# An adaLN-modulated causal attention and SiLU-gated feed-forward block

A Trainium2 kernel in raw Bass, and a series of changes to it. Each change is traced through the code, then its result is given.

The first block loads the inputs and computes the modulation, the scales and the normalised activations, which are kept as fp16 high and low parts so that three matmul passes stand in for one fp32 product. The attention block runs five engine programs, each with batch 0 unrolled and a `Fori` over batches 1 to 7, sixteen heads per batch. The tensor engine issues scores, transposed scores, context products and projections into eight PSUM banks. The vector engine takes maxima, rotations, context results and most low parts, the scalar engine exponentials and fp16 high parts, and gpsimd masks, the low parts of the probabilities and rotation sums. Counting semaphores order every shared buffer across the engines, and most per-head buffers have two alternating slots; a last block runs the gated feed-forward part.

## The inputs

The reference program's inputs, by name, type and shape:

~~~text
L0_attn_x: float32 [8, 512, 256]
L0_attn_wqkv: float32 [256, 3072]
L0_attn_wo: float32 [1024, 256]
L0_ffn_Wg: float32 [8, 256, 1024]
L0_ffn_Wu: float32 [8, 256, 1024]
L0_ffn_Wd: float32 [8, 1024, 256]
L0_c: float32 [8, 256]
L0_wmod: float32 [256, 1536]
~~~

## The kernel

This version passes the check below. Parts that the changes do not touch are left out, as marked.

~~~python
import concourse.bass as bass
from concourse import mybir
from contextlib import ExitStack
F32 = mybir.dt.float32
F16 = mybir.dt.float16
I32 = mybir.dt.int32
ACT = mybir.ActivationFunctionType
ALU = mybir.AluOpType
AX = mybir.AxisListType
P = 128
B = 8
S = 512
C = 256
H = 16
D = 64
E = 8
F = 1024
KC = C // P
TT = S // P
G = 4
HG = H // G
CC = H * D // P
FC = F // P
EPS = 1e-5
TINY = 1e-30
EXPONENT = 0x7F800000
H_SCALE = 2.0 ** 13
W_SCALE = 2.0 ** 9
O_SCALE = 2.0 ** 14
QK_SHIFT = 2.0 ** -17
V_SHIFT = 2.0 ** -13
MAX_UNIT = 2.0 ** 15
LOGIT_SCALE = (1.0 / 8.0) / (H_SCALE * W_SCALE * QK_SHIFT) ** 2
ATTN_UNSCALE = 1.0 / (H_SCALE * W_SCALE * V_SHIFT * O_SCALE)
SILU_UNSCALE = 1.0 / (H_SCALE * W_SCALE)
MID_SHIFT = 2.0 ** -19
DOWN_UNSCALE = 1.0 / (H_SCALE * W_SCALE * MID_SHIFT * O_SCALE)
LOG_EXP_SET = 6
WOFF = [0, 512, 896, 1152]
PW = 1280
MASKED = -2.0 ** 15
def flat(ap):
    return ap.rearrange("p a n -> p (a n)")
def three_passes(nc, out, stationary, moving, first, last):
    s, m = stationary, moving
    nc.tensor.matmul(out, s[0], m[0], start=first, stop=False)
    nc.tensor.matmul(out, s[0], m[1], start=False, stop=False)
    return nc.tensor.matmul(out, s[1], m[0], start=False, stop=last)
def normalise_chunk(nc, dve, tiles, ps, which, b, k, n, h32_done, hhi_done, hlo_done):
    hT_hi, hT_lo, h32, ln_mul, ln_add = tiles
    hi = flat(hT_hi[:, bass.ds(b, 1), k, :])
    lo = flat(hT_lo[:, bass.ds(b, 1), k, :])
    nc.vector.tensor_scalar(h32[:, k], ps, ln_mul[:, which, k, bass.ds(b, 1)], ln_add[:, which, k, bass.ds(b, 1)],
                            ALU.mult, ALU.add).then_inc(h32_done, 1)
    dve.wait_ge(h32_done, n + 1)
    nc.vector.tensor_copy(hi, h32[:, k]).then_inc(hhi_done, 1)
    dve.wait_ge(hhi_done, n + 1)
    nc.vector.tensor_tensor(lo, h32[:, k], hi, ALU.subtract).then_inc(hlo_done, 1)
def adaln_block_kernel(nc, x, wqkv, wo, wg, wu, wd, cT, wmod, cosT, sinT, out, x1_dram, rows_dram):
    ctx = ExitStack()
    with ctx:
        def sb(stack, name, shape, dt=F32):
            return stack.enter_context(nc.sbuf_tensor(name, shape, dt))
        def sem(stack, name):
            return stack.enter_context(nc.semaphore(name))
        bank = [ctx.enter_context(nc.psum_tensor(f"bank{i}", [P, 512], F32)) for i in range(8)]
# ... lines 67 to 71 left out
        gate = sb(ctx, "gate", [P, 2, KC, B])
        pow2 = sb(ctx, "pow2", [P, 4])
        ipow2 = sb(ctx, "ipow2", [P, 4])
        logit_scale = sb(ctx, "logit_scale", [P, 1])
        ph2sq = sb(ctx, "ph2sq", [P, 1])
        ident32 = sb(ctx, "ident32", [P, P])
        neg_half = sb(ctx, "neg_half", [P, 4 * B])
        xhat = sb(ctx, "xhat", [P, TT, C])
        mean_var = sb(ctx, "mean_var", [P, TT * B, 2])
        var_eps = sb(ctx, "var_eps", [P, TT * B])
        rstd = sb(ctx, "rstd", [P, TT * B])
        attn = ctx.enter_context(ExitStack())
        wqkv_hi = sb(attn, "wqkv_hi", [P, KC, G, 6 * P], F16)
        wqkv_lo = sb(attn, "wqkv_lo", [P, KC, G, 6 * P], F16)
        wo_hi = sb(attn, "wo_hi", [P, CC, C], F16)
        wo_lo = sb(attn, "wo_lo", [P, CC, C], F16)
        gate_rows = sb(attn, "gate_rows", [P, B, C])
        cos_t = sb(attn, "cos_t", [P, S])
        sin_t = sb(attn, "sin_t", [P, S])
        max_mask = sb(attn, "max_mask", [P, P], F16)
        ident_unit = sb(attn, "ident_unit", [P, P], F16)
        ident16 = sb(attn, "ident16", [P, P], F16)
        ones15 = sb(attn, "ones15", [P, P], F16)
        with ExitStack() as st:
            h32 = sb(st, "h32", [P, KC, S])
            norm_tiles = (hT_hi, hT_lo, h32, ln_mul, ln_add)
            x_all = sb(st, "x_all", [P, B * TT, C])
            wqkv_f = sb(st, "wqkv_f", [P, KC * G * 6 * P])
            wo_f = sb(st, "wo_f", [P, CC * C])
            wmod_f = sb(st, "wmod_f", [P, KC, 6 * C])
            c_f = sb(st, "c_f", [P, KC, B])
            c_silu = sb(st, "c_silu", [P, KC, B])
            stats = sb(st, "stats", [P, B * TT, 6])
            one_c = sb(st, "one_c", [P, 2, KC, B])
            amax = sb(st, "amax", [P, 6])
            amax_all = sb(st, "amax_all", [P, 6])
            bound = sb(st, "bound", [P, 4])
            alpha = sb(st, "alpha", [P, 4])
            tmp = sb(st, "tmp", [P, 2, KC, B])
            tmp1 = sb(st, "tmp1", [P, 1])
            x_in, w_in, wo_in, c_in, table_in = (sem(st, n) for n in ("x_in", "w_in", "wo_in", "c_in", "table_in"))
# ... lines 113 to 119 left out
            with nc.Block() as block:
# ... lines 121 to 136 left out
                    def link(ins):
                        step[0] += 1
                        ins.then_inc(const_pool, 1)
                        pool.wait_ge(const_pool, step[0])
# ... lines 141 to 159 left out
                @block.scalar
                def _(act):
                    act.wait_ge(c_in, 32)
                    nc.scalar.activation(c_silu[:], c_f[:], ACT.Silu).then_inc(silu_done, 1)
                    act.wait_ge(alpha_done, 1)
                    act.wait_ge(w_in, 16)
                    nc.scalar.activation(flat(wqkv_hi[:].rearrange("p k g n -> p k (g n)")), wqkv_f[:], ACT.Copy,
                                         scale=alpha[:, 2:3]).then_inc(wq_hi_done, 1)
                    act.wait_ge(wo_in, 16)
                    nc.scalar.activation(flat(wo_hi[:]), wo_f[:], ACT.Copy, scale=alpha[:, 3:4]).then_inc(wo_hi_done, 1)
                    act.wait_ge(rows_full, 1)
                    for i in range(B // 2):
                        nc.scalar.activation(flat(gate_rows[:, 2 * i:2 * i + 2, :]), bank[1 + i][:], ACT.Copy)
# ... lines 173 to 198 left out
                    def link(ins):
                        step[0] += 1
                        ins.then_inc(chain, 1)
                        dve.wait_ge(chain, step[0])
# ... lines 203 to 272 left out
        with ExitStack() as st:
# ... lines 274 to 288 left out
            ctx32 = sb(st, "ctx32", [P, S])
            ctx_hi = sb(st, "ctx_hi", [P, 2, CC, S], F16)
            ctx_lo = sb(st, "ctx_lo", [P, 2, CC, S], F16)
            x1_t = sb(st, "x1_t", [P, TT, C])
            stats = sb(st, "stats_b", [P, TT, 6])
            names = """pair_full pair_free rope_mul rope_sum rope_hi rope_lo q_stacked k_stacked v_ready v_hi_done v_lo_done
                s_full max_done diag_done st_full exp_done mask_done phi_done plo_done pv_full recip_done ctx_done
                ctx_part ctx_split x_loaded gated x1_done x1_stored bn_done2 agg_done var_done2 rstd_done2 xhat_done2
                h32_done2 hhi_done2 hlo_done2 log_done""".split()
            (pair_full, pair_free, rope_mul, rope_sum, rope_hi, rope_lo, q_stacked, k_stacked, v_ready, v_hi_done, v_lo_done,
             s_full, max_done, diag_done, st_full, exp_done, mask_done, phi_done, plo_done, pv_full, recip_done, ctx_done,
             ctx_part, ctx_split, x_loaded, gated, x1_done, x1_stored, bn_done, agg_done, var_done, rstd_done, xhat_done,
             h32_done, hhi_done, hlo_done, log_done) = (sem(st, n) for n in names)
            rows_out = (sem(st, "q_rows_out"), sem(st, "k_rows_out"))
            Q, K, V = 0, 1, 2
            AHEAD = 5
            STACK = 4 * 16
            pair = (bank[6], bank[7])
            def ready(eng, s, n):
                if not isinstance(n, int) or n > 0:
                    eng.wait_ge(s, n)
            def turn(b, h):
                if isinstance(b, int) and b == 0:
                    return AHEAD + h - h // HG
                return AHEAD + 12 + 15 * (b - 1) + h
            def rope_no(b, n, what):
                return 2 * (G * b + n) + what
            def value_part(v, par, half, eo):
                tiles = v[:, par, 2 * HG * half:2 * HG * (half + 1), :].rearrange("p (j two) n -> p j two n", two=2)
                return tiles[:, :, eo, eo * D:(eo + 1) * D]
            def value_source(half, eo):
                return pair[half][:].rearrange("p (j two n) -> p j two n", two=2, n=D)[:, :, eo, :]
            with nc.Block() as block:
                @block.sync
                def _(sp):
                    x_v = x.rearrange("(n p) c -> p n c", p=P)
                    x1_v = x1_dram.rearrange("(n p) c -> p n c", p=P)
                    def stack(b, n, what):
# ... lines 327 to 329 left out
                        sp.wait_ge(rows_out[what], 16 * (G * b + n) + 16)
                        ready(sp, st_full, 3 * (H * b + HG * (n - 1)))
                        for quad in range(4):
                            half = rows_dram[what, quad % 2].rearrange("(i d) l t -> d i l t", i=HG)
# ... lines 334 to 336 left out
                            else:
                                sp.dma_start(k_stack[to, n % 2], half[:, :, quad // 2]).then_inc(k_stacked, 16)
                    def batch(b, first):
                        stack(b, 1, K)
                        stack(b, 2, Q)
                        stack(b, 2, K)
                        stack(b, 3, Q)
                        stack(b, 3, K)
                        if not first:
                            sp.wait_ge(x1_done, 2 * b)
                            sp.dma_start(x1_v[:, bass.ds((b - 1) * TT, TT), :], x1_t[:]).then_inc(x1_stored, 16)
                        stack(b, 4, Q)
                        if not first:
                            sp.wait_ge(x1_stored, 16 * b)
                            sp.wait_ge(xhat_done, b)
                        sp.dma_start(x1_t[:], x_v[:, bass.ds(b * TT, TT), :]).then_inc(x_loaded, 16)
                        stack(b, 4, K)
                        stack(b, 5, Q)
# ... lines 355 to 365 left out
                def _(pe):
                    def proj(b, n, what, t):
                        ready(pe, pair_free, t)
                        b, g = ((b + 1) % B, n - G) if n >= G else (b, n)
                        if what in (Q, K):
                            for half in range(2):
                                for k in range(KC):
                                    h = (flat(hT_hi[:, bass.ds(b, 1), k, :]), flat(hT_lo[:, bass.ds(b, 1), k, :]))
                                    cols = slice((2 * what + half) * P, (2 * what + half + 1) * P)
                                    w = (wqkv_hi[:, k, g, cols], wqkv_lo[:, k, g, cols])
                                    last = three_passes(nc, pair[half][:], w, h, k == 0, k == KC - 1)
                        else:
                            for tt in range(TT):
                                for k in range(KC):
                                    rows = slice(tt * P, (tt + 1) * P)
                                    h = (flat(hT_hi[:, bass.ds(b, 1), k, rows]), flat(hT_lo[:, bass.ds(b, 1), k, rows]))
                                    w = (wqkv_hi[:, k, g, 4 * P:], wqkv_lo[:, k, g, 4 * P:])
                                    last = three_passes(nc, pair[tt // 2][:, (tt % 2) * C:(tt % 2 + 1) * C], h, w,
                                                        k == 0, k == KC - 1)
                        last.then_inc(pair_full, 1)
                    def scores_qk(b, h, qt):
                        par, i = (h // HG) % 2, h % HG
                        if i == 0 and qt == 0:
                            pe.wait_ge(q_stacked, STACK * (G * b + h // HG + 1))
                            pe.wait_ge(k_stacked, STACK * (G * b + h // HG + 1))
                        ready(pe, max_done, TT * (H * b + h) + qt - 1)
                        nc.tensor.matmul(bank[qt % 2][:, 0:(qt + 1) * P], q_stack[:, par, i, 0, qt * P:(qt + 1) * P],
                                         k_stack[:, par, i, 0:(qt + 1) * P], start=True, stop=False)
                        nc.tensor.matmul(bank[qt % 2][:, qt * P:(qt + 1) * P], ident_unit[:], max_mask[:],
                                         start=False, stop=True).then_inc(s_full, 1)
                    def scores_kq(b, h, kt):
                        par, i = (h // HG) % 2, h % HG
                        hh = H * b + h
                        at = 2 * P if kt == 3 else 0
                        to = bank[2 + min(kt, 2)][:, at:at + S - kt * P]
                        rows = slice(kt * P, (kt + 1) * P)
                        if kt < 3:
                            ready(pe, exp_done, 3 * (hh - 1) + kt + 1)
                        if kt == 0:
                            pe.wait_ge(diag_done, hh + 1)
                        nc.tensor.matmul(to, k_stack[:, par, i, rows], q_stack[:, par, i, 0, kt * P:], start=True, stop=False)
                        nc.tensor.matmul(to, k_stack[:, par, i, rows], q_stack[:, par, i, 1, kt * P:], start=False, stop=False)
                        last = nc.tensor.matmul(to, ones15[:], neg_max[:, h % 2, kt * P:], start=False, stop=True)
                        if kt != 2:
                            last.then_inc(st_full, 1)
                    def context(b, h):
                        par, i = (h // HG) % 2, h % HG
                        hh = H * b + h
                        pe.wait_ge(plo_done, hh + 1)
                        if i == 0:
                            pe.wait_ge(v_lo_done, G * b + h // HG + 1)
                        ready(pe, ctx_done, hh)
                        for kt in range(TT):
                            cols = slice(WOFF[kt], WOFF[kt] + S - kt * P)
                            v = (v_hi[:, par, kt * HG + i, :], v_lo[:, par, kt * HG + i, :])
                            last = three_passes(nc, bank[5][:, kt * P:], v, (p_hi[:, h % 2, cols], p_lo[:, h % 2, cols]),
                                                kt == 0, kt == TT - 1)
                        last.then_inc(pv_full, 1)
                    def output(b, half, t):
                        pe.wait_ge(pair_free, t)
                        if half == 0:
                            pe.wait_ge(ctx_split, CC * b + CC)
                        for tt in (2 * half, 2 * half + 1):
                            for c in range(CC):
                                rows = slice(tt * P, (tt + 1) * P)
                                c_part = (flat(ctx_hi[:, bass.ds(b % 2, 1), c, rows]), flat(ctx_lo[:, bass.ds(b % 2, 1), c, rows]))
                                last = three_passes(nc, pair[half][:, (tt % 2) * C:(tt % 2 + 1) * C], c_part,
                                                    (wo_hi[:, c, :], wo_lo[:, c, :]), c == 0, c == CC - 1)
                        last.then_inc(pair_full, 1)
                    def transposes(b, t):
                        pe.wait_ge(xhat_done, b + 1)
                        pe.wait_ge(pair_free, t)
                        for k in range(KC):
                            for tt in range(TT):
                                last = nc.tensor.transpose(pair[k][:, tt * P:(tt + 1) * P], xhat[:, tt, k * P:(k + 1) * P], ident32[:])
                        last.then_inc(pair_full, 1)
                    def batch(b, first):
                        for h in range(H):
                            g = h // HG
                            if not first or h >= 2:
                                context(b, h - 2)
                            scores_qk(b, h + 1, 0)
                            scores_qk(b, h + 1, 1)
                            scores_kq(b, h, 0)
                            scores_qk(b, h + 1, 2)
                            scores_kq(b, h, 1)
                            scores_qk(b, h + 1, 3)
                            scores_kq(b, h, 2)
                            scores_kq(b, h, 3)
                            if h % HG < 3:
                                n, what = ((g + 1, V), (g + 2, Q), (g + 2, K))[h % HG]
                                proj(b, n, what, turn(b, h))
                            elif not first and g < 2:
                                output(b - 1, g, turn(b, h))
                            elif not first and g == 2:
                                transposes(b - 1, turn(b, h))
                    for t, (n, what) in enumerate(((0, Q), (0, K), (1, Q), (1, K), (0, V))):
                        proj(0, n, what, t)
                    for qt in range(TT):
                        scores_qk(0, 0, qt)
                    batch(0, True)
                    with pe.Fori(1, B) as b:
                        batch(b, False)
                    context(B, -2)
                    context(B, -1)
                    for half in range(2):
                        output(B - 1, half, turn(B, half))
                    transposes(B - 1, turn(B, 2))
                @block.vector
                def _(dve):
                    def maxima(b, h):
                        hh = H * b + h
                        for qt in range(TT):
                            dve.wait_ge(s_full, TT * hh + qt + 1)
                            nc.vector.tensor_reduce(row_max[:, h % 2, qt:qt + 1], bank[qt % 2][:, 0:(qt + 1) * P], AX.X,
                                                    ALU.max).then_inc(max_done, 1)
                        dve.wait_ge(max_done, TT * hh + TT)
                        for qt in range(TT):
                            last = nc.vector.tensor_scalar(neg_max[:, h % 2, qt * P:(qt + 1) * P], ident16[:],
                                                           row_max[:, h % 2, qt:qt + 1], -1.0 / MAX_UNIT, ALU.mult, ALU.mult)
                        last.then_inc(diag_done, 1)
                    def release_pair():
                        nc.vector.tensor_copy(spare[:, 0:2], ident16[:, 0:2]).then_inc(pair_free, 1)
                    def rotate(b, n, what, t):
                        r = rope_no(b, n, what)
                        dve.wait_ge(pair_full, t + 1)
                        ready(dve, rope_sum, r)
                        nc.vector.tensor_tensor(rot_part[:, 0, :], pair[0][:], cos_t[:], ALU.mult)
                        nc.vector.tensor_tensor(rot_part[:, 3, :], pair[0][:], sin_t[:], ALU.mult)
                        nc.vector.tensor_tensor(rot_part[:, 1, :], pair[1][:], sin_t[:], ALU.mult)
                        nc.vector.tensor_tensor(rot_part[:, 2, :], pair[1][:], cos_t[:], ALU.mult).then_inc(rope_mul, 1)
                        dve.wait_ge(rope_mul, r + 1)
                        release_pair()
                    def rotated_lo(b, n, what):
                        dve.wait_ge(rope_hi, rope_no(b, n, what) + 1)
                        nc.vector.tensor_tensor(qk_split[:, what, :, 1, :], rot[:], qk_split[:, what, :, 0, :],
                                                ALU.subtract).then_inc(rope_lo, 1)
                    def values_lo(b, n):
                        dve.wait_ge(v_hi_done, G * b + n + 1)
                        for half in range(2):
                            for eo in range(2):
                                to, of = (value_part(v, n % 2, half, eo) for v in (v_lo, v_hi))
                                last = nc.vector.scalar_tensor_tensor(to, value_source(half, eo), V_SHIFT, of, ALU.mult, ALU.subtract)
                        last.then_inc(v_lo_done, 1)
                        dve.wait_ge(v_lo_done, G * b + n + 1)
                        release_pair()
                    def finish_context(b, h):
                        hh = H * b + h
                        mine = slice(0, D) if h % 2 == 0 else slice(D, P)
                        dve.wait_ge(recip_done, hh + 1)
                        nc.vector.tensor_tensor(ctx32[mine, :], bank[5][mine, :], recip[mine, :], ALU.mult).then_inc(ctx_done, 1)
                        if h % 2 == 1:
                            of, c = (b, h // 2) if h >= 0 else (b - 1, h // 2 + CC)
                            hi, lo = (flat(z[:, bass.ds(of % 2, 1), c, :]) for z in (ctx_hi, ctx_lo))
                            n = CC * b + h // 2 + 1
                            dve.wait_ge(ctx_done, hh + 1)
                            nc.vector.tensor_copy(hi, ctx32[:]).then_inc(ctx_part, 1)
                            dve.wait_ge(ctx_part, n)
                            nc.vector.tensor_tensor(lo, ctx32[:], hi, ALU.subtract).then_inc(ctx_split, 1)
                    def residual(b, half, t):
                        tiles = slice(2 * half, 2 * half + 2)
                        scaled = flat(xhat[:, tiles, :])
                        dve.wait_ge(pair_full, t + 1)
                        if half == 0:
                            dve.wait_ge(x_loaded, 16 * b + 16)
                        for j in range(2):
                            last = nc.vector.tensor_tensor(xhat[:, 2 * half + j, :], pair[half][:, j * C:(j + 1) * C],
                                                           flat(gate_rows[:, bass.ds(b, 1), :]), ALU.mult)
                        last.then_inc(gated, 1)
                        dve.wait_ge(gated, 2 * b + half + 1)
                        nc.vector.tensor_tensor(flat(x1_t[:, tiles, :]), scaled, flat(x1_t[:, tiles, :]), ALU.add).then_inc(x1_done, 1)
                        release_pair()
                        dve.wait_ge(x1_done, 2 * b + half + 1)
                        for tt in (2 * half, 2 * half + 1):
                            last = nc.vector.bn_stats(stats[:, tt, :], x1_t[:, tt, :])
                        last.then_inc(bn_done, 1)
                    def statistics(b):
                        dve.wait_ge(v_ready, 2)
                        dve.wait_ge(bn_done, 2 * b + 2)
                        for tt in range(TT):
                            last = nc.vector.bn_aggr(mean_var[:, tt, :], stats[:, tt, :])
                        last.then_inc(agg_done, 1)
                        dve.wait_ge(agg_done, b + 1)
                        nc.vector.tensor_scalar(var_eps[:, 0:TT], mean_var[:, 0:TT, 1], EPS, None, ALU.add).then_inc(var_done, 1)
                    def normalise(b):
                        dve.wait_ge(rstd_done, b + 1)
                        for tt in range(TT):
                            last = nc.vector.tensor_scalar(xhat[:, tt, :], x1_t[:, tt, :], mean_var[:, tt, 0:1], rstd[:, tt:tt + 1],
                                                           ALU.subtract, ALU.mult)
                        last.then_inc(xhat_done, 1)
                    def modulate(b, t, rotations):
                        dve.wait_ge(pair_full, t + 1)
                        dve.wait_ge(rope_sum, rotations)
                        for k in range(KC):
                            normalise_chunk(nc, dve, norm_tiles, pair[k][:], 1, b, k, b * KC + k, h32_done, hhi_done, hlo_done)
                        release_pair()
                    def batch(b, first):
                        for h in range(H):
                            g = h // HG
                            maxima(b, h + 1)
                            if not first or h >= 2:
                                finish_context(b, h - 2)
                            if h % HG == 0:
                                rotated_lo(b, g + 1, K)
                                if not first and g in (1, 2):
                                    residual(b - 1, g - 1, turn(b, h - 1))
                                if not first and g == 3:
                                    modulate(b - 1, turn(b, h - 1), rope_no(b, g + 1, K) + 1)
                            elif h % HG == 1:
                                values_lo(b, g + 1)
                                if not first and g == 2:
                                    statistics(b - 1)
                            elif h % HG == 2:
                                rotate(b, g + 2, Q, turn(b, h - 1))
                                if not first and g == 2:
                                    normalise(b - 1)
                            else:
                                rotated_lo(b, g + 2, Q)
                                rotate(b, g + 2, K, turn(b, h - 1))
                    for t, (n, what) in enumerate(((0, Q), (0, K), (1, Q))):
                        rotate(0, n, what, t)
                        rotated_lo(0, n, what)
                    rotate(0, 1, K, 3)
                    dve.wait_ge(v_ready, 2)
                    values_lo(0, 0)
                    maxima(0, 0)
                    batch(0, True)
                    with dve.Fori(1, B) as b:
                        batch(b, False)
                    finish_context(B, -2)
                    finish_context(B, -1)
                    for half in range(2):
                        residual(B - 1, half, turn(B, half))
                    statistics(B - 1)
                    normalise(B - 1)
                    modulate(B - 1, turn(B, 2), rope_no(B, 1, K) + 1)
                @block.scalar
                def _(act):
                    def exponents(b, h):
                        hh = H * b + h
                        ready(act, plo_done, hh - 1)
                        for j, (bk, w, to) in enumerate(((2, 512, 0), (3, 384, 512), (4, 384, 896))):
                            act.wait_ge(st_full, 3 * hh + j + 1)
                            nc.scalar.activation(p32[:, h % 2, to:to + w], bank[bk][:, 0:w], ACT.Exp,
                                                 scale=logit_scale[:]).then_inc(exp_done, 1)
                    def probs_hi(b, h):
                        hh = H * b + h
                        act.wait_ge(mask_done, hh + 1)
                        ready(act, pv_full, hh - 1)
                        nc.scalar.activation(p_hi[:, h % 2, :], p32[:, h % 2, :], ACT.Copy).then_inc(phi_done, 1)
                    def reciprocals(b, h):
                        hh = H * b + h
                        mine, sums = (slice(0, D), slice(D, P)) if h % 2 == 0 else (slice(D, P), slice(0, D))
                        act.wait_ge(pv_full, hh + 1)
                        ready(act, ctx_done, hh - 1)
                        nc.scalar.activation(recip[mine, :], bank[5][sums, :], ACT.Ln).then_inc(log_done, 1)
                        act.wait_ge(log_done, hh + 1)
                        nc.scalar.activation(recip[mine, :], recip[mine, :], ACT.Exp, scale=-1.0).then_inc(recip_done, 1)
                    def rotated_hi(b, n, what):
                        act.wait_ge(rope_sum, rope_no(b, n, what) + 1)
                        ready(act, q_stacked if what == Q else k_stacked, STACK * (G * b + n))
                        nc.scalar.activation(qk_split[:, what, :, 0, :], rot[:], ACT.Copy).then_inc(rope_hi, 1)
                    def values_hi(b, n, t):
                        act.wait_ge(pair_full, t + 1)
                        ready(act, pv_full, H * b + HG * (n - 1))
                        for half in range(2):
                            for eo in range(2):
                                last = nc.scalar.activation(value_part(v_hi, n % 2, half, eo), value_source(half, eo), ACT.Copy,
                                                            scale=V_SHIFT)
                        last.then_inc(v_hi_done, 1)
                    def batch(b, first):
                        for h in range(H):
                            g = h // HG
                            if not first or h >= 1:
                                probs_hi(b, h - 1)
                            if h % HG == 1:
                                values_hi(b, g + 1, turn(b, h - 1))
                            elif h % HG == 3:
                                rotated_hi(b, g + 2, Q)
                            elif h % HG == 0:
                                rotated_hi(b, g + 1, K)
                            if not first or h >= 2:
                                reciprocals(b, h - 2)
                            exponents(b, h)
                    nc.scalar.add_instruction(mybir.InstLoadActFuncSet(name=nc.get_next_instruction_name(), act_func_set_id=LOG_EXP_SET,
                                                                       engine=mybir.EngineType.Activation))
                    for n, what in ((0, Q), (0, K), (1, Q)):
                        rotated_hi(0, n, what)
                    act.wait_ge(v_ready, 2)
                    values_hi(0, 0, 4)
                    batch(0, True)
                    with act.Fori(1, B) as b:
                        batch(b, False)
                    probs_hi(B, -1)
                    reciprocals(B, -2)
                    reciprocals(B, -1)
                @block.gpsimd
                def _(pool):
                    def mask(b, h):
                        hh = H * b + h
                        pool.wait_ge(exp_done, 3 * hh + 3)
                        nc.gpsimd.tensor_tensor(spare[:, 2:4], ident16[:, 0:2], ident16[:, 0:2], ALU.add)
                        for kt in range(TT):
                            part = p32[:, h % 2, WOFF[kt]:WOFF[kt] + P]
                            last = nc.gpsimd.affine_select(out=part, in_=part, pattern=[[1, P]], compare_op=ALU.is_ge, fill=0.0,
                                                           base=0, channel_multiplier=-1)
                        last.then_inc(mask_done, 1)
                    def probs_lo(b, h):
                        hh = H * b + h
                        pool.wait_ge(phi_done, hh + 1)
                        nc.gpsimd.tensor_tensor(p_lo[:, h % 2, :], p32[:, h % 2, :], p_hi[:, h % 2, :], ALU.subtract).then_inc(plo_done, 1)
                    def rotate_sum(b, n, what):
                        r = rope_no(b, n, what)
                        pool.wait_ge(rope_mul, r + 1)
                        ready(pool, rope_lo, r)
                        nc.gpsimd.tensor_tensor(rot[:, 0, :], rot_part[:, 0, :], rot_part[:, 1, :], ALU.subtract)
                        nc.gpsimd.tensor_tensor(rot[:, 1, :], rot_part[:, 2, :], rot_part[:, 3, :], ALU.add).then_inc(rope_sum, 1)
                    def batch(b, first):
                        for h in range(H):
                            g = h // HG
                            if not first or h >= 1:
                                probs_lo(b, h - 1)
                            mask(b, h)
                            if h % HG == 2:
                                rotate_sum(b, g + 2, Q)
                            elif h % HG == 3:
                                rotate_sum(b, g + 2, K)
                            if not first and h == 9:
                                pool.wait_ge(var_done, b)
                                nc.gpsimd.tensor_tensor(rstd[:, 0:TT], var_eps[:, 0:TT], neg_half[:, 0:TT], ALU.pow).then_inc(rstd_done, 1)
                    nc.gpsimd.memset(v_hi[:], 1.0).then_inc(v_ready, 1)
                    nc.gpsimd.memset(v_lo[:], 0.0).then_inc(v_ready, 1)
                    for n, what in ((0, Q), (0, K), (1, Q), (1, K)):
                        rotate_sum(0, n, what)
                    batch(0, True)
                    with pool.Fori(1, B) as b:
                        batch(b, False)
                    probs_lo(B, -1)
                    pool.wait_ge(var_done, B)
                    nc.gpsimd.tensor_tensor(rstd[:, 0:TT], var_eps[:, 0:TT], neg_half[:, 0:TT], ALU.pow).then_inc(rstd_done, 1)
        attn.close()
        with ExitStack() as st:
            MC = KC * F
            acc = sb(st, "acc", [P, KC, B, S])
            w_f = sb(st, "w_f", [P, 3, MC])
            w_hi = sb(st, "w_hi", [P, 2, 3, MC], F16)
            w_lo = sb(st, "w_lo", [P, 2, 3, MC], F16)
            silu_t = sb(st, "silu_t", [P, 2, S])
# ... lines 714 to 738 left out
            PIECE = MC // 4
            def chunk_no(e, t, j):
                return (e * B + t) * FC + j
            with nc.Block() as block:
# ... lines 743 to 749 left out
                    def load(e):
                        for i, w in enumerate((wg_v, wu_v, wd_v)):
                            src = w[bass.ds(e, 1)].rearrange("e p k n -> (e p) k n")
                            sp.dma_start(w_f[:, i, :].rearrange("p (k n) -> p k n", k=src.shape[1]), src).then_inc(w_in, 16)
                    def load_x1(t, a):
                        sp.dma_start(x1_b[:, a], x1_v[:, bass.ds(t * TT, TT), :]).then_inc(x1_in[a], 16)
# ... lines 756 to 778 left out
                    def tokens(t, k):
                        return flat(hT_hi[:, bass.ds(t, 1), k, :]), flat(hT_lo[:, bass.ds(t, 1), k, :])
# ... lines 781 to 825 left out
                @block.scalar
                def _(act):
                    def gates(p, n, j):
                        act.wait_ge(g_full, n + 1)
                        nc.scalar.activation(silu_t[:, j % 2], g_bank[j % 2][:], ACT.Silu, scale=g_unscale[:, p:p + 1]).then_inc(silu_done, 1)
                    nc.scalar.preload_act_table(ACT.Silu)
                    nc.scalar.activation(silu_t[:, 0, 0:2], neg_half[:, 0:2], ACT.Copy).then_inc(silu_done, 2)
                    with act.Fori(0, E // 2) as ep:
                        for p in range(2):
                            e = 2 * ep + p
                            act.wait_ge(scal_done, e + 1)
                            with act.Fori(0, B) as t:
                                for j in range(FC):
                                    gates(p, chunk_no(e, t, j), j)
# ... lines 840 to 847 left out
                    def find_bound(n):
                        dve.wait_ge(amax_reduced, n + 1)
                        nc.vector.tensor_reduce(w_bound[:], w_amax_all[:], AX.X, ALU.max).then_inc(bound_done, 1)
                    def guard_bound(n):
                        dve.wait_ge(bound_done, 2 * n + 1)
                        nc.vector.tensor_scalar(w_bound[:], w_bound[:], TINY, None, ALU.max).then_inc(bound_done, 1)
                    def find_pow2(p, i, n):
                        dve.wait_ge(bound_done, 2 * n + 2)
                        nc.vector.tensor_scalar(w_pow2[:, p, bass.ds(i, 1)].bitcast(I32), w_bound[:].bitcast(I32), EXPONENT, None,
                                                ALU.bitwise_and).then_inc(pow_done, 1)
                    def invert_pow2(p, i, n):
                        dve.wait_ge(pow_done, n + 1)
                        nc.vector.reciprocal(w_ipow2[:, p, bass.ds(i, 1)], w_pow2[:, p, bass.ds(i, 1)]).then_inc(ipow_done, 1)
                    def find_alpha(p, i, n):
                        dve.wait_ge(ipow_done, n + 1)
                        nc.vector.tensor_scalar(w_alpha[:], w_ipow2[:, p, bass.ds(i, 1)], w_step[:, bass.ds(i, 1)], None,
                                                ALU.mult).then_inc(alpha_done, 1)
                    def derive_first(p, n):
                        dve.wait_ge(ipow_done, n)
                        nc.vector.tensor_scalar(g_unscale[:, p:p + 1], w_pow2[:, p, 0:1], pow2[:, 1:2], SILU_UNSCALE, ALU.mult, ALU.mult)
                        nc.vector.tensor_scalar(pgud[:], w_pow2[:, p, 0:1], w_pow2[:, p, 1:2], w_pow2[:, p, 2:3],
                                                ALU.mult, ALU.mult).then_inc(scal_a, 1)
                    def derive_second(p, e):
                        nc.vector.tensor_scalar(mid_scale[:, p:p + 1], w_ipow2[:, p, 0:1], ipow2[:, 1:2], MID_SHIFT, ALU.mult, ALU.mult)
                        dve.wait_ge(scal_a, e + 1)
                        nc.vector.tensor_scalar(down_unscale[:, p:p + 1], pgud[:], ph2sq[:], DOWN_UNSCALE,
                                                ALU.mult, ALU.mult).then_inc(scal_done, 1)
# ... lines 875 to 924 left out
                                def even(j):
                                    if j == 1:
                                        dve.wait_ge(w_in, 48 * (e + 2))
                                    if 2 <= j < 6:
                                        amax_piece(tp, j - 2, n)
# ... lines 930 to 943 left out
                            def derive(j):
                                if j == 1:
                                    derive_first(1 - p, 3 * e + 6)
                                if j == 2:
                                    derive_second(1 - p, e + 1)
# ... lines 949 to 986 left out
def rotary_tables():
# ... lines 988 to 992 left out
    return [np.ascontiguousarray(np.tile(f(angle).astype(np.float32) * np.float32(QK_SHIFT), (HG, 1))) for f in (np.cos, np.sin)]
def kernel(L0_attn_x, L0_attn_wqkv, L0_attn_wo, L0_ffn_Wg, L0_ffn_Wu, L0_ffn_Wd, L0_c, L0_wmod):
# ... lines 995 to 1014 left out
    args = [nc.dram_tensor(n, a.shape, mybir.dt.from_np(a.dtype), kind="ExternalInput").ap() for n, a in arrays.items()]
    args.append(nc.dram_tensor("out", (B * S, C), F32, kind="ExternalOutput").ap())
    args.append(nc.dram_tensor("x1", (B * S, C), F32, kind="Internal").ap())
    args.append(nc.dram_tensor("rows", (2, 2, P, 2, S), F16, kind="Internal").ap())
# ... lines 1019 to 1022 left out
~~~

## The check

Each version is built for the chip and then run in the instruction-level simulator with its race detector on. The run must end, and the outputs must be finite and agree with the reference within bounds. A version can fail by a data race (a PSUM bank conflict among them), a semaphore race, a deadlock, NaN or inf, wrong values, a read of memory that it has not written, or a refusal by the build. The simulator fills memory that was never written with NaN and refuses most reads of bytes that still belong to an earlier tile.

## Change 1, to the kernel above

~~~diff
--- before.py
+++ after.py
@@ -446,12 +446,10 @@
                                 context(b, h - 2)
                             scores_qk(b, h + 1, 0)
                             scores_qk(b, h + 1, 1)
-                            scores_kq(b, h, 0)
+                            for kt in range(TT):
+                                scores_kq(b, h, kt)
                             scores_qk(b, h + 1, 2)
-                            scores_kq(b, h, 1)
                             scores_qk(b, h + 1, 3)
-                            scores_kq(b, h, 2)
-                            scores_kq(b, h, 3)
                             if h % HG < 3:
                                 n, what = ((g + 1, V), (g + 2, Q), (g + 2, K))[h % HG]
                                 proj(b, n, what, turn(b, h))
@@ -512,6 +510,8 @@
                     def finish_context(b, h):
                         hh = H * b + h
                         mine = slice(0, D) if h % 2 == 0 else slice(D, P)
+                        if h % 2 == 0:
+                            ready(dve, ctx_split, CC * b + h // 2)
                         dve.wait_ge(recip_done, hh + 1)
                         nc.vector.tensor_tensor(ctx32[mine, :], bank[5][mine, :], recip[mine, :], ALU.mult).then_inc(ctx_done, 1)
                         if h % 2 == 1:
@@ -636,20 +636,20 @@
                     def batch(b, first):
                         for h in range(H):
                             g = h // HG
+                            if h % HG == 1:
+                                values_hi(b, g + 1, turn(b, h - 1))
                             if not first or h >= 1:
                                 probs_hi(b, h - 1)
-                            if h % HG == 1:
-                                values_hi(b, g + 1, turn(b, h - 1))
-                            elif h % HG == 3:
-                                rotated_hi(b, g + 2, Q)
-                            elif h % HG == 0:
-                                rotated_hi(b, g + 1, K)
                             if not first or h >= 2:
                                 reciprocals(b, h - 2)
                             exponents(b, h)
+                            if h % HG == 2:
+                                rotated_hi(b, g + 2, Q)
+                            elif h % HG == 3:
+                                rotated_hi(b, g + 2, K)
                     nc.scalar.add_instruction(mybir.InstLoadActFuncSet(name=nc.get_next_instruction_name(), act_func_set_id=LOG_EXP_SET,
                                                                        engine=mybir.EngineType.Activation))
-                    for n, what in ((0, Q), (0, K), (1, Q)):
+                    for n, what in ((0, Q), (0, K), (1, Q), (1, K)):
                         rotated_hi(0, n, what)
                     act.wait_ge(v_ready, 2)
                     values_hi(0, 0, 4)
@@ -685,11 +685,11 @@
                             g = h // HG
                             if not first or h >= 1:
                                 probs_lo(b, h - 1)
-                            mask(b, h)
                             if h % HG == 2:
                                 rotate_sum(b, g + 2, Q)
                             elif h % HG == 3:
                                 rotate_sum(b, g + 2, K)
+                            mask(b, h)
                             if not first and h == 9:
                                 pool.wait_ge(var_done, b)
                                 nc.gpsimd.tensor_tensor(rstd[:, 0:TT], var_eps[:, 0:TT], neg_half[:, 0:TT], ALU.pow).then_inc(rstd_done, 1)
~~~

The change groups the four `scores_kq` calls, adds a `ctx_split` wait to `finish_context`, moves `values_hi`, `rotated_hi` and `mask` within their batches, and adds a prologue `rotated_hi` for `(1, K)`. Two things are to be checked: whether every `rope_sum`, `rope_hi` and `rope_lo` wait is met in the new order, and whether `scores_kq` can finish before `scores_qk(b, h + 1, 2)` is issued.

`rope_no` counts Q then K of each group. `rotated_hi` now runs as (0, Q), (0, K), (1, Q), (1, K), then Q at `h % HG == 2` and K at 3, which is the same order. The prologue's (1, K) waits for `rope_sum` 4, which needs `rope_mul` 4 and `rope_lo` 3, all from prologue work. In the loop, `rotate_sum` needs `rotate` of the same vector iteration and the preceding `rotated_lo`. That chain uses `mask(b, h - 1)`, not `mask(b, h)`, which now follows the sum. The final K call waits for 2 * 33 + 2 = 68, and gpsimd makes 4 + 8 * 8 = 68 sums.

`scores_kq(b, h, kt)` waits for `diag_done` hh + 1, from `maxima(b, h)`, whose four scores were issued one iteration earlier. Its largest `exp_done` count is 3 * hh, from `exponents(b, h - 1)`. Neither uses `scores_qk(b, h + 1, 2)`.

`values_hi` at h = 4g + 1 needs `pv_full` 16b + 4g, ending with `context(b, 4g - 1)`, whose `probs_hi` ran one scalar iteration earlier. The `ctx_split` count is what the preceding odd head leaves.

Verdict: it passes the check.

Result: the version passed the check.

## Change 2, to the kernel above

~~~diff
--- before.py
+++ after.py
@@ -35,7 +35,6 @@
 SILU_UNSCALE = 1.0 / (H_SCALE * W_SCALE)
 MID_SHIFT = 2.0 ** -19
 DOWN_UNSCALE = 1.0 / (H_SCALE * W_SCALE * MID_SHIFT * O_SCALE)
-LOG_EXP_SET = 6
 WOFF = [0, 512, 896, 1152]
 PW = 1280
 MASKED = -2.0 ** 15
@@ -647,8 +646,7 @@
                             if not first or h >= 2:
                                 reciprocals(b, h - 2)
                             exponents(b, h)
-                    nc.scalar.add_instruction(mybir.InstLoadActFuncSet(name=nc.get_next_instruction_name(), act_func_set_id=LOG_EXP_SET,
-                                                                       engine=mybir.EngineType.Activation))
+                    nc.scalar.preload_act_table(ACT.Ln)
                     for n, what in ((0, Q), (0, K), (1, Q)):
                         rotated_hi(0, n, what)
                     act.wait_ge(v_ready, 2)
~~~

The change replaces the explicit load of activation table set `LOG_EXP_SET` with `preload_act_table(ACT.Ln)` and deletes the constant. Two things are to be checked: whether each `Ln`, `Exp` and `Copy` in the attention block runs with a table set that holds it, and whether nothing left in the kernel uses `LOG_EXP_SET`.

The scalar calls of the attention block use `ACT.Exp`, `ACT.Ln` and `ACT.Copy`. The Trainium skill, on its page "ScalarE: Activation LUTs", states that copy is in every table set and that a pass of the back end puts a load before every activation that needs one. The removed instruction was a load ahead of the first `rotated_hi`, and `nc.scalar.preload_act_table(ACT.Ln)` stands at the same point. It names no tensor, raises no semaphore and waits for none. If the set it picks lacks `Exp`, the pass places a further load before that `Exp`, which costs time but still evaluates the right function. The order of the data is untouched: `act.wait_ge(log_done, hh + 1)` still separates the `Ln` from the `Exp` that reads `recip`.

`LOG_EXP_SET` is printed twice, once as the constant and once as `act_func_set_id=LOG_EXP_SET`. The diff removes both, so no printed expression names it. The method that takes its place is already called, with `ACT.Silu`, in the last block.

Verdict: it passes the check.

Result: the version passed the check.

## Change 3, on top of change 1

~~~diff
--- before.py
+++ after.py
@@ -446,10 +446,12 @@
                                 context(b, h - 2)
                             scores_qk(b, h + 1, 0)
                             scores_qk(b, h + 1, 1)
-                            for kt in range(TT):
-                                scores_kq(b, h, kt)
+                            scores_kq(b, h, 0)
                             scores_qk(b, h + 1, 2)
+                            scores_kq(b, h, 1)
                             scores_qk(b, h + 1, 3)
+                            scores_kq(b, h, 2)
+                            scores_kq(b, h, 3)
                             if h % HG < 3:
                                 n, what = ((g + 1, V), (g + 2, Q), (g + 2, K))[h % HG]
                                 proj(b, n, what, turn(b, h))
@@ -562,26 +564,27 @@
                     def batch(b, first):
                         for h in range(H):
                             g = h // HG
-                            maxima(b, h + 1)
-                            if not first or h >= 2:
-                                finish_context(b, h - 2)
                             if h % HG == 0:
-                                rotated_lo(b, g + 1, K)
                                 if not first and g in (1, 2):
                                     residual(b - 1, g - 1, turn(b, h - 1))
                                 if not first and g == 3:
                                     modulate(b - 1, turn(b, h - 1), rope_no(b, g + 1, K) + 1)
                             elif h % HG == 1:
                                 values_lo(b, g + 1)
-                                if not first and g == 2:
-                                    statistics(b - 1)
                             elif h % HG == 2:
                                 rotate(b, g + 2, Q, turn(b, h - 1))
-                                if not first and g == 2:
-                                    normalise(b - 1)
                             else:
+                                rotate(b, g + 2, K, turn(b, h - 1))
                                 rotated_lo(b, g + 2, Q)
-                                rotate(b, g + 2, K, turn(b, h - 1))
+                            maxima(b, h + 1)
+                            if not first or h >= 2:
+                                finish_context(b, h - 2)
+                            if h % HG == 0:
+                                rotated_lo(b, g + 1, K)
+                            if not first and h == 9:
+                                statistics(b - 1)
+                            if not first and h == 10:
+                                normalise(b - 1)
                     for t, (n, what) in enumerate(((0, Q), (0, K), (1, Q))):
                         rotate(0, n, what, t)
                         rotated_lo(0, n, what)
~~~

The change interleaves `scores_kq` with `scores_qk` again and, in the vector batch, puts `maxima` and `finish_context` after most of the residual, value and rotation work. Two things are to be checked: whether `rotate` for K ahead of `rotated_lo` for Q leaves `rot` and `rot_part` intact until read, and whether work placed before `maxima(b, h + 1)` waits only on signals that do not depend on it.

`rotate` for K, with r = `rope_no(b, n, K)`, writes `rot_part` after `rope_sum` reaches r, so the Q sum has read it. It does not touch `rot`. `rot` is rewritten by the K `rotate_sum`, which waits for `rope_lo` r, and `rotated_lo` for Q raises that count as it finishes reading `rot`. Its own `rope_hi` wait is fed by the scalar engine's iteration h - 1. Both buffers stay intact until read.

Ahead of `maxima(b, h + 1)`, every `pair_full` wait is for `turn(b, h - 1)`, issued in the tensor engine's iteration h - 1 behind the scores of head h. `maxima(b, h)` has already consumed those. `values_lo` needs `values_hi`, whose `pv_full` 16b + 4g ends with `context(b, h - 2)`, first in tensor iteration h; that needs `finish_context(b, h - 3)` and `probs_lo(b, h - 2)`, both one iteration old. `modulate` needs the K sum rotated at h = 11.

The tensor engine stands at `scores_qk(b, h + 1, 2)` until `maxima(b, h + 1)` begins. Behind it are `scores_kq(b, h, 1)` and later calls, and no early vector work waits for those.

Verdict: it passes the check.

Result: the version passed the check.

## Change 4, on top of change 2

~~~diff
--- before.py
+++ after.py
@@ -626,7 +626,6 @@
                         nc.scalar.activation(qk_split[:, what, :, 0, :], rot[:], ACT.Copy).then_inc(rope_hi, 1)
                     def values_hi(b, n, t):
                         act.wait_ge(pair_full, t + 1)
-                        ready(act, pv_full, H * b + HG * (n - 1))
                         for half in range(2):
                             for eo in range(2):
                                 last = nc.scalar.activation(value_part(v_hi, n % 2, half, eo), value_source(half, eo), ACT.Copy,
~~~

The change removes the `pv_full` wait from `values_hi`, leaving its `pair_full` wait. Two things are to be checked: whether the remaining waits order every `context` read of a `v_hi` half before `values_hi` rewrites it, and whether `values_lo`, which waits on `v_hi_done`, rewrites `v_lo` only after `context` has read it.

At h = 4g + 1, `values_hi` for group g + 1 rewrites the `v_hi` half that group g - 1 used. The last reader of that half is `context(b, 4g - 1)`, issued as `context(b, h - 2)` at the start of the tensor engine's iteration 4g + 1. The waits left ahead of the write are these. `probs_hi(b, 4g)` waits for `pv_full` 16b + 4g - 1, which ends with head 4g - 2. The `pair_full` count comes from `proj` at the end of tensor iteration 4g. `reciprocals(b, 4g - 1)`, which waits for one count more, stands after `values_hi`.

The first such rewrite is at b = 0, h = 5, into half 0; the one at h = 1 fills half 1, which no context has read. Once `proj` raises `pair_full`, the tensor engine goes on to `context(0, 3)`, which reads tile 3 of half 0 for `kt` 0. The copy with `half` 0 and `eo` 1 writes tiles 1, 3, 5 and 7. Nothing orders the two accesses.

`values_lo` at h = 5 follows `finish_context(0, 3)`, whose `recip_done` 4 rests on `pv_full` 4. So `v_lo` is safe, and `v_hi` is raced.

Verdict: it fails with a data race.

Result: the version failed with a data race.

~~~text
RaceCondition: Single-core race (core 0)
WRITE(v_hi) without proper synchronization with prior op READ(v_hi) which is PE instruction #394, but this WRITE is only synchronized with PE instructions through #392.
Prior Instruction I-1059 :  PE Matmult out=[dt.float32@bank5_set:[[512, 128], [1, 512]]] in=[dt.float16@p_lo_set+1280:[[2560, 128], [1, 512]], dt.float16@v_hi_set+384:[[4096, 128], [1, 128]]] start_tensor_calc=False stop_tensor_calc=False tile_size=(128, 128) tile_position=(0, 0) 
Current Instruction I-4958 : ACT Activation out=[dt.float16@v_hi_set+192:[[4096, 128], [256, 4], [1, 64]]] in=[dt.float32@bank6_set+64:[[512, 128], [128, 4], [1, 64]], 0, 0.0001220703125, 0] func=ActivationFunctionType.Copy 
~~~

## Change 5, on top of change 3

~~~diff
--- before.py
+++ after.py
@@ -446,12 +446,10 @@
                                 context(b, h - 2)
                             scores_qk(b, h + 1, 0)
                             scores_qk(b, h + 1, 1)
-                            scores_kq(b, h, 0)
+                            for kt in range(TT):
+                                scores_kq(b, h, kt)
                             scores_qk(b, h + 1, 2)
-                            scores_kq(b, h, 1)
                             scores_qk(b, h + 1, 3)
-                            scores_kq(b, h, 2)
-                            scores_kq(b, h, 3)
                             if h % HG < 3:
                                 n, what = ((g + 1, V), (g + 2, Q), (g + 2, K))[h % HG]
                                 proj(b, n, what, turn(b, h))
@@ -512,8 +510,6 @@
                     def finish_context(b, h):
                         hh = H * b + h
                         mine = slice(0, D) if h % 2 == 0 else slice(D, P)
-                        if h % 2 == 0:
-                            ready(dve, ctx_split, CC * b + h // 2)
                         dve.wait_ge(recip_done, hh + 1)
                         nc.vector.tensor_tensor(ctx32[mine, :], bank[5][mine, :], recip[mine, :], ALU.mult).then_inc(ctx_done, 1)
                         if h % 2 == 1:
~~~

The change groups the four `scores_kq` calls ahead of the last two `scores_qk` calls and removes the `ctx_split` wait from `finish_context`. Two things are to be checked: whether an even head's write to `ctx32` is still ordered after the earlier reads into `ctx_hi` and `ctx_lo`, and whether the waits in `scores_kq` are met without those two `scores_qk` calls.

For an odd head, `finish_context` waits for `ctx_part` after the copy into `ctx_hi`, then issues a subtract that reads `ctx32` and raises `ctx_split`. The next even head now writes `ctx32[0:64]` after a `recip_done` wait alone. Inside a batch, `maxima(b, h + 1)` stands between them, and its wait for `max_done` is on reductions issued after the subtract, so it covers that read.

At the end of batch 7 nothing stands between. Iteration h = 15 rotates first, then runs `maxima(7, 16)` and `finish_context(7, 13)`, and `finish_context(B, -2)` follows at once. It waits for `recip_done` 127. Behind that count lie `pv_full` 127 and, in `context(B, -2)`, `ctx_done` 126. Head 13, hh 125, raises 126 with its multiply, ahead of the copy. The `ctx_part` wait reaches as far as the copy. No wait reaches the subtract, so the write to `ctx32` races with its read.

The waits in `scores_kq` are met: `diag_done` hh + 1 and `exp_done` up to 3 * hh come from `maxima(b, h)` and `exponents(b, h - 1)`, neither of which uses the two delayed scores.

Verdict: it fails with a data race.

Result: the version failed with a data race.

~~~text
RaceCondition: Single-core race (core 0)
WRITE(ctx32) without proper synchronization with prior op READ(ctx32) which is DVE instruction #2232, but this WRITE is only synchronized with DVE instructions through #2231.
Prior Instruction I-4809 : DVE TensorTensor out=[dt.float16@ctx_lo_set:R[DVE_tmp_4810][[8192, 128], [1, 512]]] in=[dt.float32@ctx32_set:[[512, 128], [1, 512]], dt.float16@ctx_hi_set:R[DVE_tmp_4804][[8192, 128], [1, 512]]] op=AluOpType.subtract  update:S[ctx_split]++1
Current Instruction I-4815 : DVE TensorTensor wait:S[recip_done]>=127 out=[dt.float32@ctx32_set:[[512, 64], [1, 512]]] in=[dt.float32@bank5_set:[[512, 64], [1, 512]], dt.float32@recip_set:[[512, 64], [1, 512]]] op=AluOpType.mult  update:S[ctx_done]++1
~~~

## Change 6, to the kernel above

~~~diff
--- before.py
+++ after.py
@@ -512,6 +512,8 @@
                     def finish_context(b, h):
                         hh = H * b + h
                         mine = slice(0, D) if h % 2 == 0 else slice(D, P)
+                        if h % 2 == 0:
+                            ready(dve, ctx_split, CC * b + h // 2)
                         dve.wait_ge(recip_done, hh + 1)
                         nc.vector.tensor_tensor(ctx32[mine, :], bank[5][mine, :], recip[mine, :], ALU.mult).then_inc(ctx_done, 1)
                         if h % 2 == 1:
~~~

The change makes `finish_context` wait, for even `h`, until `ctx_split` reaches `CC * b + h // 2` before it writes `ctx32`. Two things are to be checked: whether that count is reached by earlier `finish_context` calls for every `b` and `h`, including `h = -2`, and whether the wait leaves `ctx_done` arriving in time for `context` and `reciprocals`.

`ctx_split` rises once per odd head, at the subtract that ends `finish_context`, so after an odd h it holds `CC * b + h // 2 + 1`, with `CC` = 8. For an even h the preceding call is h - 1, which leaves 8b + h / 2, exactly the new count. At b = 0, h = 0 the count is 0 and `ready` skips it. At h = -2 it is 8b - 1: in batch 1 that is 7, the odd heads 1 to 13 that batch 0 finished. After the loop, `finish_context(B, -2)` asks for 63, and `finish_context(7, 13)` has left 56 + 6 + 1 = 63.

`ctx_done` for the even head is raised by the multiply behind this wait. The subtract that supplies the count was issued earlier on the same vector queue, and its own wait, on `ctx_part`, is met by the copy just before it. The Trainium skill, on its page "TensorE: Matmul & The Clock Gate", calls the vector queue strict FIFO, so the subtract runs before the wait needs it and no other engine is involved. `context` at `ctx_done` hh and `reciprocals` at hh - 1 therefore still get their counts, and no circle arises.

Verdict: it passes the check.

Result: the version passed the check.
